# A change to a kernel

A Trainium2 kernel in Tile for eight cores. Each change is traced through the code before it is run; then its result is given, and at the end why.

## The inputs

From the reference program:

~~~python
kernel_name = 'mk_prb_d1_jaxref_r4_5e4d83'
~~~

The reference program's inputs, by name, type and shape, before any split over the cores:

~~~text
L0_attn_x: bfloat16 [2, 1024, 512]
L0_attn_Wq: bfloat16 [512, 512]
L0_attn_Wk: bfloat16 [512, 512]
L0_attn_Wv: bfloat16 [512, 512]
L0_attn_Wg: bfloat16 [512, 512]
L0_attn_Wo: bfloat16 [512, 512]
L0_attn_gamma: bfloat16 [512]
L0_attn_beta: bfloat16 [512]
L0_ffn_up_kernel: bfloat16 [512, 2048]
L0_ffn_up_bias: bfloat16 [2048]
L0_ffn_down_kernel: bfloat16 [2048, 512]
L0_ffn_down_bias: bfloat16 [512]
~~~

## The kernel

This version passes the check below. Parts that the changes do not touch are left out, as marked.

~~~python
import concourse.bass as bass
import concourse.tile as tile
from concourse import mybir
BF = mybir.dt.bfloat16
F32 = mybir.dt.float32
I16 = mybir.dt.int16
A = mybir.AluOpType
ACT = mybir.ActivationFunctionType
X = mybir.AxisListType.X
D = 512
EPS = 1e-5
_CORES8 = ("core_a", "core_b", "hbm")
def input_shard_spec():
    head = (("core_b", "hbm"), None)
    return {
        "L0_attn_Wq": head,
        "L0_attn_Wk": head,
        "L0_attn_Wv": head,
        "L0_attn_Wg": head,
        "L0_ffn_up_kernel": (None, _CORES8),
        "L0_ffn_down_kernel": (_CORES8, None),
    }
def kernel(tc: tile.TileContext, ins: dict, outs: list) -> None:
# ... lines 24 to 26 left out
    V, S, P, T = nc.vector, nc.scalar, nc.gpsimd, nc.tensor
# ... lines 28 to 31 left out
    ):
        def mk(shape, dt, name):
            return sb.tile(shape, dt, name=name)
        wup = mk([128, 8, 1024], BF, "wup")
        wdn = mk([128, 2, 8, 512], BF, "wdn")
# ... lines 37 to 42 left out
        ) as cc:
# ... lines 44 to 49 left out
            for nm in ("g", "v", "k", "q"):
                wn[nm] = mk([128, 512], BF, "wn_" + nm)
            def load_w(eng, nm):
                eng.dma_start(out=wn[nm][:], in_=ins["L0_attn_W" + nm][:, :])
            xb = mk([128, 8, 512], BF, "xb")
            def load_x(n0, n1):
                nc.sync.dma_start(
                    out=xb[:, n0:n1, :],
                    in_=x[bass.ds(bidx, 1), 128 * n0:128 * n1, :].rearrange("o (n p) d -> p (o n) d", p=128),
                )
# ... lines 60 to 84 left out
            L = mk([128, 4, 32], BF, "Lmat")
# ... lines 86 to 101 left out
            H = mk([128, 8], BF, "Hmat")
# ... lines 103 to 126 left out
            M = [mk([128, 32, 17], F32, f"M{i}") for i in range(2)]
            Ts = [mk([128, 32, 17], BF, f"T{i}") for i in range(2)]
            for i in range(2):
                V.memset(dfull[i][:, :, 16:17], 0.0)
                V.memset(M[i][:, :, 16:17], 0.0)
            def quant(pq, wt, G, tag):
                am = mk([128, G, 4], F32, tag + "am")
                g = G // len(pq)
                for k, part in enumerate(pq):
                    V.tensor_reduce(out=am[:, g * k:g * k + g], in_=part, axis=X, op=A.max, apply_absolute_value=True)
                    yield
                ab = mk([128, G, 4], BF, tag + "ab")
                V.tensor_scalar(out=ab[:], in0=am[:], scalar1=1e-30, scalar2=None, op0=A.max)
                yield
                sc4 = mk([128, G, 4], BF, tag + "sc4")
                V.tensor_scalar(out=sc4[:].bitcast(I16), in0=ab[:].bitcast(I16), scalar1=0x7F80, scalar2=None,
                                op0=A.bitwise_and)
                yield
                inv = mk([128, G, 4], BF, tag + "inv")
                V.tensor_scalar(out=inv[:].bitcast(I16), in0=sc4[:].bitcast(I16), scalar1=-1, scalar2=0x7F00 + 0x100,
                                op0=A.mult, op1=A.add)
                yield
                def over_rows(t):
                    return t[:].unsqueeze(2).to_broadcast([128, G, 32, 4])
                xs = mk([128, G, 32, 4], BF, tag + "xs")
                V.tensor_tensor(out=xs[:], in0=wt, in1=over_rows(inv), op=A.mult)
                yield
                pe = mk([128, G, 32, 4], BF, tag + "pe")
                V.tensor_scalar(out=pe[:].bitcast(I16), in0=xs[:].bitcast(I16), scalar1=0x7F80, scalar2=None,
                                op0=A.bitwise_and)
                yield
                V.tensor_scalar(out=xs[:].bitcast(I16), in0=xs[:].bitcast(I16), scalar1=1, scalar2=None,
                                op0=A.bitwise_or)
                yield
                V.tensor_scalar(out=pe[:], in0=pe[:], scalar1=1.0, scalar2=96.0, op0=A.max, op1=A.mult)
                yield
                V.tensor_tensor(out=xs[:], in0=xs[:], in1=pe[:], op=A.add)
                yield
                V.tensor_tensor(out=xs[:], in0=xs[:], in1=pe[:], op=A.subtract)
                yield
                V.tensor_scalar(out=xs[:], in0=xs[:], scalar1=6.0, scalar2=-6.0, op0=A.min, op1=A.max)
                yield
                sc = mk([128, G, 4], BF, tag + "sc")
                V.tensor_scalar(out=sc[:], in0=sc4[:], scalar1=0.25, scalar2=None, op0=A.mult)
                yield
                qf = mk([128, G, 128], BF, tag + "qf")
                V.tensor_tensor(out=qf[:].rearrange("p g (j b) -> p g j b", j=32), in0=xs[:],
                                in1=over_rows(sc), op=A.mult)
                yield qf
            def steps(g, n):
                for _ in range(n):
                    r = next(g)
                return r
            def evac(eng, out, in_):
                return S.copy(out=out, in_=in_) if eng is S else eng.tensor_copy(out, in_)
            wT = mk([128, 4, 4, 128], BF, "wT")
# ... lines 183 to 199 left out
            psum = {}
            def w_mean(nm):
                junk = mk([128, 512], BF, "junk" + nm)
                sm = mk([128, 1], F32, "wsum" + nm)
                S.activation(out=junk[:], in_=wn[nm][:], func=ACT.Copy, accum_out=sm[:])
                mean[nm] = mk([128, 1], BF, "wnm" + nm)
                S.activation(out=mean[nm][:], in_=sm[:], func=ACT.Copy, scale=-1.0 / D)
            def w_transpose(nm):
                p_w = pw.tile([128, 4, 128], F32, name="p_w", tag="w")
# ... lines 209 to 211 left out
                psum["w" + nm] = p_w
            def w_evac(nm):
                S.activation(out=wT[:, :, wT_at[nm], :], in_=psum["w" + nm][:], func=ACT.Copy,
                             scale=-1.0 if nm == "g" else 1.0)
            def x_transpose(n):
                p_x = pt.tile([128, 4, 128], BF, name="p_x", tag="tr")
                for kt in range(4):
                    T.transpose(p_x[:, kt, :], xb[:, n, 128 * kt:128 * kt + 128], ident[:])
                psum["x", n] = p_x
            def x_evac(n, eng):
                evac(eng, xT[:, :, 128 * n:128 * n + 128], psum["x", n][:])
            def gram(n0):
                p_gm = pw.tile([128, 2, 129], F32, name="p_gm", tag="w")
                for i in range(2):
                    for kt in range(4):
                        xs = xT[:, kt, 128 * (n0 + i):128 * (n0 + i) + 128]
                        T.matmul(p_gm[:, i, 0:128], lhsT=xs, rhs=xs, start=kt == 0, stop=kt == 3)
                    for kt in range(4):
                        xs = xT[:, kt, 128 * (n0 + i):128 * (n0 + i) + 128]
                        T.matmul(p_gm[:, i, 128:129], lhsT=xs, rhs=onesm[:, 0:1], start=kt == 0, stop=kt == 3)
                psum["gm", n0] = p_gm
            def gram_read(n0):
                for i in range(2):
                    n = n0 + i
                    dj = mk([128, 128], F32, f"dj{n}")
                    V.scalar_tensor_tensor(out=dj[:], in0=psum["gm", n0][:, i, 0:128], scalar=1.0 / D, in1=ident[:],
                                           op0=A.mult, op1=A.mult, accum_out=ss[:, n:n + 1])
                V.tensor_copy(sx[:, n0:n0 + 2], psum["gm", n0][:, :, 128])
            def halves(hf):
                return slice(512 * hf, 512 * hf + 512), slice(4 * hf, 4 * hf + 4)
            def rstd():
                V.scalar_tensor_tensor(out=m2[:], in0=sx[:], scalar=1.0 / (D * D), in1=sx[:], op0=A.mult, op1=A.mult)
                V.scalar_tensor_tensor(out=ss[:], in0=ss[:], scalar=EPS, in1=m2[:], op0=A.add, op1=A.subtract)
                lv = mk([128, 8], F32, "lv")
                S.activation(out=lv[:], in_=ss[:], func=ACT.Ln)
                S.activation(out=rs[:], in_=lv[:], func=ACT.Exp, scale=-0.5)
                V.scalar_tensor_tensor(out=rs2[:], in0=rs[:], scalar=32.0 ** -0.5, in1=rs[:], op0=A.mult, op1=A.mult)
            def vg(n0):
                p_vg = pm.tile([128, 2, 256], F32, name="p_vg", tag="mm")
                for i in range(2):
                    n = n0 + i
                    for kt in range(4):
                        T.matmul(p_vg[:, i, :], lhsT=xT[:, kt, 128 * n:128 * n + 128],
                                 rhs=wT[:, kt, 2:4, :].rearrange("p a b -> p (a b)"), start=kt == 0, stop=kt == 3)
                psum["vg", n0] = p_vg
            def vg_read(n0):
                p_vg = psum["vg", n0]
                for i in range(2):
                    n = n0 + i
                    S.activation(out=ez[:, n, :], in_=p_vg[:, i, 128:256], func=ACT.Exp, scale=rs[:, n:n + 1])
                for i in range(2):
                    n = n0 + i
                    V.tensor_scalar(out=vt[:, n, :], in0=p_vg[:, i, 0:128], scalar1=rs2[:, n:n + 1], scalar2=None,
                                    op0=A.mult)
            def gate_clamp(hf):
                _, n4 = halves(hf)
                V.tensor_scalar(out=ez[:, n4, :], in0=ez[:, n4, :], scalar1=1e18, scalar2=None, op0=A.min)
            def gate(hf):
                _, n4 = halves(hf)
                S.activation(out=gt[:, n4, :], in_=ez[:, n4, :], func=ACT.Ln, bias=1.0)
            def decay(hf):
                p_b = pm.tile([128, 512], F32, name="p_b", tag="mm")
                for i in range(4):
                    T.matmul(p_b[:, 128 * i:128 * i + 128], lhsT=gt[:, 4 * hf + i, :],
                             rhs=L[:].rearrange("p a b -> p (a b)"), start=True, stop=True)
                p_h = pt.tile([128, 4, 8], F32, name="p_h", tag="tr")
                for i in range(4):
                    T.matmul(p_h[:, i, :], lhsT=gt[:, 4 * hf + i, :], rhs=H[:], start=True, stop=True)
                psum["b", hf] = p_b
                psum["h", hf] = p_h
            def decay_read(hf):
                sl, _ = halves(hf)
                S.activation(out=en[:, sl], in_=psum["b", hf][:], func=ACT.Exp, scale=1.0)
                S.activation(out=ep[:, sl], in_=psum["b", hf][:], func=ACT.Exp, scale=-1.0)
            def half_sums(hf):
                V.tensor_copy(hs[:, 32 * hf:32 * hf + 32], psum["h", hf][:].rearrange("p a b -> p (a b)"))
            def qk(nm, hf):
                sl, _ = halves(hf)
                pool, tag = {("k", 0): (pw, "w"), ("q", 0): (pw, "w"), ("k", 1): (pm, "mm"), ("q", 1): (pt, "tr")}[nm, hf]
                p_qk = pool.tile([128, 512], F32, name="p_qk", tag=tag)
                for kt in range(4):
                    T.matmul(p_qk[:], lhsT=wT[:, kt, wT_at[nm], :], rhs=xT[:, kt, sl], start=kt == 0, stop=kt == 3)
                psum[nm, hf] = p_qk
            def qk_read(nm, hf):
                sl, _ = halves(hf)
                dst, e = (k1, en) if nm == "k" else (q1, ep)
                V.scalar_tensor_tensor(out=dst[:, sl], in0=e[:, sl], scalar=1e30, in1=psum[nm, hf][:],
                                       op0=A.min, op1=A.mult)
            def k_transpose(hf):
                p_kt = pt.tile([128, 4, 128], BF, name="p_kt", tag="tr")
                for i in range(4):
                    n = 4 * hf + i
                    T.transpose(p_kt[:, i, :], k1[:, 128 * n:128 * n + 128], ident[:])
                psum["kt", hf] = p_kt
            def k_evac(hf):
                _, n4 = halves(hf)
                S.copy(out=kt_[:, n4, :], in_=psum["kt", hf][:])
            mvo = mk([128, 2, 2], F32, "mvo")
            rso = mk([128, 2], F32, "rso")
            r2 = mk([128, 2], F32, "r2")
            xnT = mk([128, 4, 256], BF, "xnT")
            def own_stats():
                for t in range(2):
                    st = mk([128, 6], F32, f"sto{t}")
                    V.bn_stats(out=st[:], in_=xo[:, t, :])
                    V.bn_aggr(out=mvo[:, t, :], in_=st[:])
                veo = mk([128, 2], F32, "veo")
                V.tensor_scalar(out=veo[:], in0=mvo[:, :, 1], scalar1=EPS, scalar2=None, op0=A.add)
                P.tensor_tensor(out=rso[:], in0=veo[:], in1=nhalf[:], op=A.pow)
                P.tensor_tensor(out=r2[:], in0=rso[:], in1=rso[:], op=A.mult)
            xn = [mk([128, 4, 32, 4], BF, f"xn{t}") for t in range(2)]
            def own_norm(t):
                V.tensor_scalar(out=xn[t][:], in0=xo[:, t, :].rearrange("p (k b j) -> p k j b", j=32, b=4),
                                scalar1=mvo[:, t, 0:1], scalar2=rso[:, t:t + 1], op0=A.subtract, op1=A.mult)
            def own_transpose(t):
                p_x = pt.tile([128, 4, 128], BF, name="p_xn", tag="tr")
                for i in range(4):
                    T.transpose(p_x[:, i, :], xn[t][:, i].rearrange("p a b -> p (a b)"), ident[:])
                psum["xn", t] = p_x
            def own_evac(t, eng):
                evac(eng, xnT[:, :, 128 * t:128 * t + 128], psum["xn", t][:])
            ub = mk([128, 16], F32, "ub")
            gf = mk([128, 4], F32, "gf")
            gb = mk([128, 4, 2], BF, "gb")
            woT = mk([128, 4, 512], BF, "woT")
            wgT = mk([128, 4, 512], BF, "wgT")
            ubp = mk([8, 2, 32, 4], BF, "ubp")
            def vectors():
                V.tensor_copy(ubp[:], ubr[:].rearrange("p (h b j) -> p h j b", j=32, b=4))
                p_g = pt.tile([128, 24], BF, name="p_g", tag="tr")
                for fh in range(2):
                    T.transpose(p_g[:, 8 * fh:8 * fh + 8], ubp[:, fh].rearrange("p a b -> p (a b)"), ident[0:8, 0:8])
                T.transpose(p_g[:, 16:24], gbr[:], ident[0:8, 0:8])
                V.tensor_copy(ub[:], p_g[:, 0:16])
                V.tensor_copy(gf[:], p_g[:, 16:20])
                V.tensor_copy(gb[:].rearrange("p c t -> p t c"), p_g[:, 16:24].rearrange("p (t c) -> p t c", t=2))
            def wo_transpose(ot):
                p_w = pt.tile([128, 4, 128], BF, name="p_wo", tag="tr")
                for ct in range(4):
                    T.transpose(p_w[:, ct, :], wo_n[:, ot, 128 * ct:128 * ct + 128], ident[:])
                psum["wo", ot] = p_w
            def wo_evac(ot, eng):
                evac(eng, woT[:, :, 128 * ot:128 * ot + 128], psum["wo", ot][:])
            def wo_gamma():
                for ct in range(4):
                    V.tensor_scalar(out=wgT[:, ct, :], in0=woT[:, ct, :], scalar1=gf[:, ct:ct + 1], scalar2=None,
                                    op0=A.mult)
            def wo_rows():
                p_c = pm.tile([2, 512], F32, name="p_c", tag="mm")
                for ct in range(4):
                    T.matmul(p_c[:], lhsT=gb[:, ct, :], rhs=woT[:, ct, :], start=ct == 0, stop=ct == 3)
                V.tensor_copy(cb[0:2, :], p_c[:])
            hT = mk([128, 16, 256], BF, "hT")
            def up(ft):
                r, fh = ft // 2, ft % 2
                p_u = pm.tile([128, 256], F32, name="p_u", tag="mm")
                for i in range(4):
                    o = i * 256 + fh * 128
                    T.matmul(p_u[:], lhsT=wup[:, r, o:o + 128], rhs=xnT[:, i, :], start=i == 0, stop=i == 3)
                S.activation(out=hT[:, ft, :], in_=p_u[:], func=ACT.Gelu_apprx_tanh,
                             bias=ub[:, 8 * fh + r:8 * fh + r + 1])
            warm = mk([128, 512], BF, "warm")
            with tc.manual_schedule(engines={mybir.EngineType.PE, mybir.EngineType.DVE, mybir.EngineType.Activation}):
                with tc.psum_pool(name="pw", bufs=2) as pw, tc.psum_pool(name="pq", bufs=2) as pq:
                    p_dummy = pm.tile([128, 512], F32, name="p_dummy", tag="mm")
                    def spin(n):
                        for _ in range(n):
                            T.matmul(p_dummy[:], lhsT=warm[:, 0:128], rhs=warm[:], start=True, stop=True)
# ... lines 380 to 383 left out
                    for nh in range(2):
                        p_up = pq.tile([128, 4, 128], BF, name="p_up", tag="q")
# ... lines 386 to 390 left out
                    def up_copy(nh):
                        S.copy(out=wt_up[:, 4 * nh:4 * nh + 4].rearrange("p g j b -> p g b j"), in_=up_src[nh])
# ... lines 393 to 425 left out
                    p_dn = pq.tile([128, 8, 128], BF, name="p_dn", tag="q")
                    dn_src = p_dn[:].rearrange("p g (b j) -> p g b j", j=32)
                    for dq in range(4):
                        for fh in range(2):
                            T.transpose(p_dn[:, 2 * dq + fh, :], dn_n[:, fh, 128 * dq:128 * dq + 128], ident[:])
                    qd = [quant([dn_src[:, 4 * ch:4 * ch + 4]], wt_dn[:, 4 * ch:4 * ch + 4], 4, f"d{ch}")
                          for ch in range(2)]
                    gram(0)
                    x_transpose(6)
# ... lines 435 to 444 left out
                    for i in range(2):
                        pb = (pq, pt)[i].tile([128, 2, 256], BF, name="pb_up", tag=("q", "tr")[i])
# ... lines 447 to 455 left out
                    upq = mk([128, 4, 2, 32, 4], BF, "upq")
                    def up_pack(i, eng):
                        for k in range(2):
                            evac(eng, upq[:, 2 * i + k].rearrange("p h j b -> p h b j"),
                                 pb_up[i][:, k].rearrange("p (h b j) -> p h b j", j=32, h=2))
                    up_pack(0, S)
                    up_pack(1, V)
                    inc_u = cc.remote_dma_broadcast_einops(
                        wup[:], upq[:].rearrange("p i h j b -> p (i h j b)"), remote_sem=cc.sems[0],
                        repeat="R p c -> S p R c")
                    cc.wait_inc(cc.sems[0], inc_u, acquire=[wup[:]])
                    gram_read(4)
                    gram_read(6)
                    rstd()
                    qk("k", 0)
                    steps(qd[0], 2)
                    vg_read(0)
                    vg(4)
                    vg_read(2)
                    vg(6)
                    gate_clamp(0)
                    qk("q", 0)
                    vg_read(4)
                    gate(0)
                    vg_read(6)
                    gate_clamp(1)
                    decay(0)
                    decay_read(0)
                    gate(1)
                    steps(qd[1], 2)
                    half_sums(0)
                    decay(1)
                    steps(qd[0], 2)
                    steps(qd[1], 2)
                    qk_read("k", 0)
                    for ch in range(2):
                        S.copy(out=wt_dn[:, 4 * ch:4 * ch + 4].rearrange("p g j b -> p g b j"),
                               in_=dn_src[:, 4 * ch:4 * ch + 4])
                    qk_read("q", 0)
                    k_transpose(0)
                    k_evac(0)
                y = [mk([128, 8, 2, 32], BF, f"y{i}") for i in range(2)]
                with tc.psum_pool(name="pg", bufs=1) as pg:
                    GL = pg.tile([128, 4, 2, 8, 32], F32, name="GL")
                    def chunks(hf):
                        for c in range(16 * hf, 16 * hf + 16):
                            for h in range(4):
                                yield c, c // 4, c % 4, slice(32 * (c % 4), 32 * (c % 4) + 32), slice(32 * h, 32 * h + 32), h
                    def state_decay(hf):
                        hv = hs[:, 32 * hf:32 * hf + 32].rearrange("p (c t) -> p c t", t=2)
                        ds = mk([128, 16], F32, f"ds{hf}")
                        if hf == 0:
                            V.tensor_tensor(out=ds[:, 0:15], in0=hv[:, 0:15, 1], in1=hv[:, 1:16, 0], op=A.add)
                            V.tensor_copy(ds[:, 15:16], hv[:, 15, 1:2])
                        else:
                            V.tensor_tensor(out=ds[:, 1:16], in0=hv[:, 0:15, 1], in1=hv[:, 1:16, 0], op=A.add)
                            V.tensor_copy(ds[:, 0:1], hv[:, 0, 0:1])
                        dd = mk([128, 16], F32, f"dd{hf}")
                        S.activation(out=dd[:], in_=ds[:], func=ACT.Exp, scale=-1.0)
                        P.tensor_copy(dfull[hf][:, :, 0:16], dd[:].unsqueeze(1).to_broadcast([128, 32, 16]))
                    def after(ins, done):
                        tc.add_manual_dep(ins.ins, done.ins.name, mybir.DependencyInfo(
                            mybir.DependencyClass.Sync, mybir.DependencyReason.DATA),
                            reason="row tiles of one bank in turn")
                    def scores(hf, done=()):
                        done = list(done)
                        for c, n, s, sp, hp, h in chunks(hf):
                            cs = slice(32 * c, 32 * c + 32)
                            m = T.matmul(GL[sp, h, 0, n, :], lhsT=k1[hp, cs], rhs=q1[hp, cs], start=True, stop=True)
                            if n == 4 * hf:
                                for d in done:
                                    after(m, d)
                    def states(hf):
                        for c, n, s, sp, hp, h in chunks(hf):
                            T.matmul(GL[hp, s, 1, n, :], lhsT=kt_[sp, n, hp], rhs=vt[sp, n, hp], start=True, stop=True)
                    def states_read(hf):
                        if hf == 0:
                            S.copy(out=M[0][:, :, 0:16].rearrange("p v (n s) -> p s n v", s=4), in_=GL[:, :, 1, 0:4])
                        else:
                            o = M[1][:, :, 1:17].rearrange("p v (n s) -> p s n v", s=4)
                            S.copy(out=o[:, 0:3], in_=GL[:, 0:3, 1, 4:8])
                            S.copy(out=o[:, 3, 0:3], in_=GL[:, 3, 1, 4:7])
                    def scan(hf):
                        if hf:
                            V.tensor_copy(M[1][:, :, 0], Ts[0][:, :, 15])
                        V.tensor_tensor_scan(out=Ts[hf][:].rearrange("p a b -> p (a b)"),
                                             data0=M[hf][:].rearrange("p a b -> p (a b)"),
                                             data1=dfull[hf][:].rearrange("p a b -> p (a b)"), initial=0.0,
                                             op0=A.add, op1=A.mult)
                    def mask(hf):
                        n4 = slice(4 * hf, 4 * hf + 4)
                        V.copy_predicated(Asb[:, :, n4], cmask[:, 0:4].unsqueeze(1).to_broadcast([128, 4, 4, 32]),
                                          GL[:, :, 0, n4])
                    def intra(hf):
                        for c, n, s, sp, hp, h in chunks(hf):
                            T.matmul(GL[hp, s, 0, n, :], lhsT=vt[sp, n, hp], rhs=Asb[sp, h, n, :],
                                     start=n == 4 * hf, stop=False)
                        p_k = pt.tile([1, 1], F32, name="p_k", tag="tr")
                        tc.keep_in_program_order(
                            T.matmul(p_k[:], lhsT=onesm[:, 0:1], rhs=onesm[:, 0:1], start=True, stop=True))
                        mark = mk([1, 1], F32, f"mark{hf}")
                        return S.copy(out=mark[:], in_=p_k[:])
                    def inter(hf, marked):
                        for c, n, s, sp, hp, h in chunks(hf):
                            if c == 0:
                                continue
                            st = Ts[0][hp, :, c - 1] if hf == 0 else Ts[1][hp, :, c - 16]
                            m = T.matmul(GL[hp, s, 0, n, :], lhsT=st, rhs=q1[hp, 32 * c:32 * c + 32], start=False,
                                         stop=n == 4 * hf + 3)
                            if c - 16 * hf <= 4:
                                after(m, marked)
                    def y_read(hf):
                        n4 = slice(4 * hf, 4 * hf + 4)
                        for i, eng in ((0, S), (1, V)):
                            done = evac(eng, y[i][:, n4].rearrange("p n s t -> p s n t"), GL[:, 2 * i:2 * i + 2, 0, n4])
                            yield done
                    state_decay(0)
                    qk("k", 1)
                    scores(0)
                    states(0)
                    decay_read(1)
                    half_sums(1)
                    state_decay(1)
                    own_stats()
                    states_read(0)
                    mask(0)
                    qk("q", 1)
                    qk_read("k", 1)
                    scan(0)
                    k_transpose(1)
                    m0 = intra(0)
                    qk_read("q", 1)
                    k_evac(1)
                    own_norm(0)
                    own_norm(1)
                    inter(0, m0)
                    own_transpose(0)
                    own_transpose(1)
                    scores(1, y_read(0))
                    states(1)
                    states_read(1)
                    mask(1)
                    scan(1)
                    own_evac(0, S)
                    own_evac(1, V)
                    vectors()
                    up(0)
                    up(1)
                    m1 = intra(1)
                    up(2)
                    up(3)
                    inter(1, m1)
                    steps(qd[0], 8)
                    d_qf = [steps(qd[0], 1), None]
                    list(y_read(1))
                inc_y = 0
                for i in range(2):
                    inc_y += cc.remote_dma_broadcast_einops(
                        yr[:, :, 64 * i:64 * i + 64], y[i][:].rearrange("p n s t -> p (n s t)"),
                        remote_sem=cc.sems[3], rearrange="R p (S t) -> S p R t")
                cc.wait_inc(cc.sems[3], inc_y, acquire=[yr[:]])
                with tc.psum_pool(name="po", bufs=1) as po:
                    dnq = [mk([128, 512], BF, f"dnq{ch}") for ch in range(2)]
                    inc_d = [None, None]
                    def dn_send(ch):
                        pb = pt.tile([128, 2, 256], BF, name="pb_dn", tag="tr")
                        for fh in range(2):
                            for dq in range(2):
                                T.transpose(pb[:, fh, 128 * dq:128 * dq + 128], d_qf[ch][:, 2 * dq + fh, :], ident[:])
                        S.copy(out=dnq[ch][:], in_=pb[:].rearrange("p a b -> p (a b)"))
                        inc_d[ch] = cc.remote_dma_broadcast_einops(wdn[:, ch], dnq[ch][:], remote_sem=cc.sems[1 + ch],
                                                                   repeat="R p c -> S p R c")
                    dn_send(0)
                    up(4)
                    d_qf[1] = steps(qd[1], 9)
                    up(5)
                    up(6)
                    dn_send(1)
                    for ot in range(4):
                        wo_transpose(ot)
                        wo_evac(ot, S)
                        up(7 + ot)
                    wo_gamma()
                    wo_rows()
                    ysq = mk([128, 8, 128], BF, "ysq")
                    V.tensor_tensor(out=ysq[:], in0=yr[:], in1=yr[:], op=A.mult)
                    up(11)
                    p_m = pt.tile([1, 256], F32, name="p_m", tag="tr")
                    p_s = pt.tile([128, 2, 2], F32, name="p_s", tag="tr")
                    for t in range(2):
# ... lines 646 to 658 left out
                    V.tensor_tensor(out=var[:], in0=var[:], in1=r2[:], op=A.mult)
                    V.tensor_scalar(out=var[:], in0=var[:], scalar1=EPS, scalar2=None, op0=A.add)
                    ry = mk([128, 2], F32, "ry")
                    P.tensor_tensor(out=ry[:], in0=var[:], in1=nhalf[:], op=A.pow)
                    V.tensor_tensor(out=ry[:], in0=ry[:], in1=rso[:], op=A.mult)
                    for ft in range(12, 16):
                        up(ft)
                    att = mk([128, 2, 512], F32, "att")
                    for t in range(2):
                        p_o = po.tile([128, 512], F32, name=f"p_o{t}")
# ... lines 669 to 674 left out
                    p_d = [po.tile([128, 512], F32, name=f"p_d{t}") for t in range(2)]
                    for ch in range(2):
                        cc.wait_inc(cc.sems[1 + ch], inc_d[ch], acquire=[wdn[:, ch]])
                        cs = slice(256 * ch, 256 * ch + 256)
                        for t in range(2):
# ... lines 680 to 687 left out
                            inc_o = cc.remote_dma_broadcast_einops(gath[:, :, t, cs], res[:, t, cs],
                                                                   remote_sem=cc.sems[4 + k], repeat="R p c -> S p R c")
                            cc.wait_inc(cc.sems[4 + k], inc_o, acquire=[gath[:, :, t, cs]])
                            nc.sync.dma_start(out=out[t, :, cs].rearrange("(r p) d -> p r d", p=128),
                                              in_=gath[:, :, t, cs])
~~~

## The check

Each version is built for the chip and then run in the instruction-level simulator with its race detector on. The run must end, and the outputs must be finite and agree with the reference within bounds. A version can fail by a data race, a semaphore race, a deadlock, NaN or inf, wrong values, a read of memory that it has not written, or a refusal by the build. The simulator fills memory that was never written with NaN and refuses most reads of bytes that still belong to an earlier tile. Tile gives a tile its slot at its first write; tiles of one tag take their slots in the order in which the code first writes them, while other ready work may be reordered; a deadlock over slots is found when the kernel is built.

## Change 1, to the kernel above

~~~diff
--- before.py
+++ after.py
@@ -129,48 +129,48 @@
             for i in range(2):
                 V.memset(dfull[i][:, :, 16:17], 0.0)
                 V.memset(M[i][:, :, 16:17], 0.0)
-            def quant(pq, wt, G, tag):
+            def quant(pq, wt, G, tag, E=V):
                 am = mk([128, G, 4], F32, tag + "am")
                 g = G // len(pq)
                 for k, part in enumerate(pq):
                     V.tensor_reduce(out=am[:, g * k:g * k + g], in_=part, axis=X, op=A.max, apply_absolute_value=True)
                     yield
                 ab = mk([128, G, 4], BF, tag + "ab")
-                V.tensor_scalar(out=ab[:], in0=am[:], scalar1=1e-30, scalar2=None, op0=A.max)
+                E.tensor_scalar(out=ab[:], in0=am[:], scalar1=1e-30, scalar2=None, op0=A.max)
                 yield
                 sc4 = mk([128, G, 4], BF, tag + "sc4")
-                V.tensor_scalar(out=sc4[:].bitcast(I16), in0=ab[:].bitcast(I16), scalar1=0x7F80, scalar2=None,
+                E.tensor_scalar(out=sc4[:].bitcast(I16), in0=ab[:].bitcast(I16), scalar1=0x7F80, scalar2=None,
                                 op0=A.bitwise_and)
                 yield
                 inv = mk([128, G, 4], BF, tag + "inv")
-                V.tensor_scalar(out=inv[:].bitcast(I16), in0=sc4[:].bitcast(I16), scalar1=-1, scalar2=0x7F00 + 0x100,
+                E.tensor_scalar(out=inv[:].bitcast(I16), in0=sc4[:].bitcast(I16), scalar1=-1, scalar2=0x7F00 + 0x100,
                                 op0=A.mult, op1=A.add)
                 yield
                 def over_rows(t):
                     return t[:].unsqueeze(2).to_broadcast([128, G, 32, 4])
                 xs = mk([128, G, 32, 4], BF, tag + "xs")
-                V.tensor_tensor(out=xs[:], in0=wt, in1=over_rows(inv), op=A.mult)
+                E.tensor_tensor(out=xs[:], in0=wt, in1=over_rows(inv), op=A.mult)
                 yield
                 pe = mk([128, G, 32, 4], BF, tag + "pe")
-                V.tensor_scalar(out=pe[:].bitcast(I16), in0=xs[:].bitcast(I16), scalar1=0x7F80, scalar2=None,
+                E.tensor_scalar(out=pe[:].bitcast(I16), in0=xs[:].bitcast(I16), scalar1=0x7F80, scalar2=None,
                                 op0=A.bitwise_and)
                 yield
-                V.tensor_scalar(out=xs[:].bitcast(I16), in0=xs[:].bitcast(I16), scalar1=1, scalar2=None,
+                E.tensor_scalar(out=xs[:].bitcast(I16), in0=xs[:].bitcast(I16), scalar1=1, scalar2=None,
                                 op0=A.bitwise_or)
                 yield
-                V.tensor_scalar(out=pe[:], in0=pe[:], scalar1=1.0, scalar2=96.0, op0=A.max, op1=A.mult)
-                yield
-                V.tensor_tensor(out=xs[:], in0=xs[:], in1=pe[:], op=A.add)
-                yield
-                V.tensor_tensor(out=xs[:], in0=xs[:], in1=pe[:], op=A.subtract)
-                yield
-                V.tensor_scalar(out=xs[:], in0=xs[:], scalar1=6.0, scalar2=-6.0, op0=A.min, op1=A.max)
+                E.tensor_scalar(out=pe[:], in0=pe[:], scalar1=1.0, scalar2=96.0, op0=A.max, op1=A.mult)
+                yield
+                E.tensor_tensor(out=xs[:], in0=xs[:], in1=pe[:], op=A.add)
+                yield
+                E.tensor_tensor(out=xs[:], in0=xs[:], in1=pe[:], op=A.subtract)
+                yield
+                E.tensor_scalar(out=xs[:], in0=xs[:], scalar1=6.0, scalar2=-6.0, op0=A.min, op1=A.max)
                 yield
                 sc = mk([128, G, 4], BF, tag + "sc")
-                V.tensor_scalar(out=sc[:], in0=sc4[:], scalar1=0.25, scalar2=None, op0=A.mult)
+                E.tensor_scalar(out=sc[:], in0=sc4[:], scalar1=0.25, scalar2=None, op0=A.mult)
                 yield
                 qf = mk([128, G, 128], BF, tag + "qf")
-                V.tensor_tensor(out=qf[:].rearrange("p g (j b) -> p g j b", j=32), in0=xs[:],
+                E.tensor_tensor(out=qf[:].rearrange("p g (j b) -> p g j b", j=32), in0=xs[:],
                                 in1=over_rows(sc), op=A.mult)
                 yield qf
             def steps(g, n):
@@ -285,9 +285,21 @@
                 S.activation(out=ep[:, sl], in_=psum["b", hf][:], func=ACT.Exp, scale=-1.0)
             def half_sums(hf):
                 V.tensor_copy(hs[:, 32 * hf:32 * hf + 32], psum["h", hf][:].rearrange("p a b -> p (a b)"))
+            def state_decay(hf):
+                hv = hs[:, 32 * hf:32 * hf + 32].rearrange("p (c t) -> p c t", t=2)
+                ds = mk([128, 16], F32, f"ds{hf}")
+                if hf == 0:
+                    V.tensor_tensor(out=ds[:, 0:15], in0=hv[:, 0:15, 1], in1=hv[:, 1:16, 0], op=A.add)
+                    V.tensor_copy(ds[:, 15:16], hv[:, 15, 1:2])
+                else:
+                    V.tensor_tensor(out=ds[:, 1:16], in0=hv[:, 0:15, 1], in1=hv[:, 1:16, 0], op=A.add)
+                    V.tensor_copy(ds[:, 0:1], hv[:, 0, 0:1])
+                dd = mk([128, 16], F32, f"dd{hf}")
+                S.activation(out=dd[:], in_=ds[:], func=ACT.Exp, scale=-1.0)
+                P.tensor_copy(dfull[hf][:, :, 0:16], dd[:].unsqueeze(1).to_broadcast([128, 32, 16]))
             def qk(nm, hf):
                 sl, _ = halves(hf)
-                pool, tag = {("k", 0): (pw, "w"), ("q", 0): (pw, "w"), ("k", 1): (pm, "mm"), ("q", 1): (pt, "tr")}[nm, hf]
+                pool, tag = {("k", 0): (pw, "w"), ("q", 0): (pw, "w"), ("k", 1): (pq, "q"), ("q", 1): (pq, "q")}[nm, hf]
                 p_qk = pool.tile([128, 512], F32, name="p_qk", tag=tag)
                 for kt in range(4):
                     T.matmul(p_qk[:], lhsT=wT[:, kt, wT_at[nm], :], rhs=xT[:, kt, sl], start=kt == 0, stop=kt == 3)
@@ -310,19 +322,24 @@
             rso = mk([128, 2], F32, "rso")
             r2 = mk([128, 2], F32, "r2")
             xnT = mk([128, 4, 256], BF, "xnT")
+            so = mk([128, 2, 2], F32, "so")
+            def own_sums():
+                for t in range(2):
+                    for k, func in enumerate((ACT.Copy, ACT.Square)):
+                        junk = mk([128, 512], BF, f"junko{t}{k}")
+                        S.activation(out=junk[:], in_=xo[:, t, :], func=func, accum_out=so[:, k, t:t + 1])
             def own_stats():
-                for t in range(2):
-                    st = mk([128, 6], F32, f"sto{t}")
-                    V.bn_stats(out=st[:], in_=xo[:, t, :])
-                    V.bn_aggr(out=mvo[:, t, :], in_=st[:])
+                P.tensor_scalar(out=mvo[:], in0=so[:], scalar1=1.0 / D, scalar2=None, op0=A.mult)
                 veo = mk([128, 2], F32, "veo")
-                V.tensor_scalar(out=veo[:], in0=mvo[:, :, 1], scalar1=EPS, scalar2=None, op0=A.add)
+                P.tensor_tensor(out=veo[:], in0=mvo[:, 0, :], in1=mvo[:, 0, :], op=A.mult)
+                P.tensor_tensor(out=veo[:], in0=mvo[:, 1, :], in1=veo[:], op=A.subtract)
+                P.tensor_scalar(out=veo[:], in0=veo[:], scalar1=EPS, scalar2=None, op0=A.add)
                 P.tensor_tensor(out=rso[:], in0=veo[:], in1=nhalf[:], op=A.pow)
                 P.tensor_tensor(out=r2[:], in0=rso[:], in1=rso[:], op=A.mult)
             xn = [mk([128, 4, 32, 4], BF, f"xn{t}") for t in range(2)]
             def own_norm(t):
-                V.tensor_scalar(out=xn[t][:], in0=xo[:, t, :].rearrange("p (k b j) -> p k j b", j=32, b=4),
-                                scalar1=mvo[:, t, 0:1], scalar2=rso[:, t:t + 1], op0=A.subtract, op1=A.mult)
+                P.tensor_scalar(out=xn[t][:], in0=xo[:, t, :].rearrange("p (k b j) -> p k j b", j=32, b=4),
+                                scalar1=mvo[:, 0, t:t + 1], scalar2=rso[:, t:t + 1], op0=A.subtract, op1=A.mult)
             def own_transpose(t):
                 p_x = pt.tile([128, 4, 128], BF, name="p_xn", tag="tr")
                 for i in range(4):
@@ -337,7 +354,7 @@
             wgT = mk([128, 4, 512], BF, "wgT")
             ubp = mk([8, 2, 32, 4], BF, "ubp")
             def vectors():
-                V.tensor_copy(ubp[:], ubr[:].rearrange("p (h b j) -> p h j b", j=32, b=4))
+                P.tensor_copy(ubp[:], ubr[:].rearrange("p (h b j) -> p h j b", j=32, b=4))
                 p_g = pt.tile([128, 24], BF, name="p_g", tag="tr")
                 for fh in range(2):
                     T.transpose(p_g[:, 8 * fh:8 * fh + 8], ubp[:, fh].rearrange("p a b -> p (a b)"), ident[0:8, 0:8])
@@ -354,7 +371,7 @@
                 evac(eng, woT[:, :, 128 * ot:128 * ot + 128], psum["wo", ot][:])
             def wo_gamma():
                 for ct in range(4):
-                    V.tensor_scalar(out=wgT[:, ct, :], in0=woT[:, ct, :], scalar1=gf[:, ct:ct + 1], scalar2=None,
+                    P.tensor_scalar(out=wgT[:, ct, :], in0=woT[:, ct, :], scalar1=gf[:, ct:ct + 1], scalar2=None,
                                     op0=A.mult)
             def wo_rows():
                 p_c = pm.tile([2, 512], F32, name="p_c", tag="mm")
@@ -362,16 +379,29 @@
                     T.matmul(p_c[:], lhsT=gb[:, ct, :], rhs=woT[:, ct, :], start=ct == 0, stop=ct == 3)
                 V.tensor_copy(cb[0:2, :], p_c[:])
             hT = mk([128, 16, 256], BF, "hT")
-            def up(ft):
-                r, fh = ft // 2, ft % 2
-                p_u = pm.tile([128, 256], F32, name="p_u", tag="mm")
-                for i in range(4):
-                    o = i * 256 + fh * 128
-                    T.matmul(p_u[:], lhsT=wup[:, r, o:o + 128], rhs=xnT[:, i, :], start=i == 0, stop=i == 3)
-                S.activation(out=hT[:, ft, :], in_=p_u[:], func=ACT.Gelu_apprx_tanh,
-                             bias=ub[:, 8 * fh + r:8 * fh + r + 1])
+            def up(r):
+                p_u = pm.tile([128, 2, 256], F32, name="p_u", tag="mm")
+                for fh in range(2):
+                    for i in range(4):
+                        o = i * 256 + fh * 128
+                        T.matmul(p_u[:, fh, :], lhsT=wup[:, r, o:o + 128], rhs=xnT[:, i, :], start=i == 0, stop=i == 3)
+                psum["u", r] = p_u
+            def gelu(r):
+                for fh in range(2):
+                    S.activation(out=hT[:, 2 * r + fh, :], in_=psum["u", r][:, fh, :], func=ACT.Gelu_apprx_tanh,
+                                 bias=ub[:, 8 * fh + r:8 * fh + r + 1])
+            dnq = [mk([128, 512], BF, f"dnq{ch}") for ch in range(2)]
+            inc_d = [None, None]
+            def dn_send(ch):
+                pb = pt.tile([128, 2, 256], BF, name="pb_dn", tag="tr")
+                for fh in range(2):
+                    for dq in range(2):
+                        T.transpose(pb[:, fh, 128 * dq:128 * dq + 128], d_qf[ch][:, 2 * dq + fh, :], ident[:])
+                S.copy(out=dnq[ch][:], in_=pb[:].rearrange("p a b -> p (a b)"))
+                inc_d[ch] = cc.remote_dma_broadcast_einops(wdn[:, ch], dnq[ch][:], remote_sem=cc.sems[1 + ch],
+                                                           repeat="R p c -> S p R c")
             warm = mk([128, 512], BF, "warm")
-            with tc.manual_schedule(engines={mybir.EngineType.PE, mybir.EngineType.DVE, mybir.EngineType.Activation}):
+            with tc.manual_schedule(engines={mybir.EngineType.PE, mybir.EngineType.DVE, mybir.EngineType.Activation, mybir.EngineType.Pool}):
                 with tc.psum_pool(name="pw", bufs=2) as pw, tc.psum_pool(name="pq", bufs=2) as pq:
                     p_dummy = pm.tile([128, 512], F32, name="p_dummy", tag="mm")
                     def spin(n):
@@ -428,7 +458,7 @@
                     for dq in range(4):
                         for fh in range(2):
                             T.transpose(p_dn[:, 2 * dq + fh, :], dn_n[:, fh, 128 * dq:128 * dq + 128], ident[:])
-                    qd = [quant([dn_src[:, 4 * ch:4 * ch + 4]], wt_dn[:, 4 * ch:4 * ch + 4], 4, f"d{ch}")
+                    qd = [quant([dn_src[:, 4 * ch:4 * ch + 4]], wt_dn[:, 4 * ch:4 * ch + 4], 4, f"d{ch}", (V, P)[ch])
                           for ch in range(2)]
                     gram(0)
                     x_transpose(6)
@@ -464,36 +494,51 @@
                         wup[:], upq[:].rearrange("p i h j b -> p (i h j b)"), remote_sem=cc.sems[0],
                         repeat="R p c -> S p R c")
                     cc.wait_inc(cc.sems[0], inc_u, acquire=[wup[:]])
+                    own_sums()
+                    own_stats()
                     gram_read(4)
                     gram_read(6)
                     rstd()
                     qk("k", 0)
-                    steps(qd[0], 2)
+                    steps(qd[0], 1)
                     vg_read(0)
                     vg(4)
                     vg_read(2)
                     vg(6)
+                    for ch in range(2):
+                        S.copy(out=wt_dn[:, 4 * ch:4 * ch + 4].rearrange("p g j b -> p g b j"),
+                               in_=dn_src[:, 4 * ch:4 * ch + 4])
                     gate_clamp(0)
-                    qk("q", 0)
+                    steps(qd[1], 1)
+                    own_norm(0)
+                    own_norm(1)
+                    steps(qd[0], 3)
                     vg_read(4)
                     gate(0)
+                    qk("q", 0)
                     vg_read(6)
                     gate_clamp(1)
                     decay(0)
-                    decay_read(0)
+                    S.activation(out=en[:, 0:512], in_=psum["b", 0][:], func=ACT.Exp, scale=1.0)
                     gate(1)
-                    steps(qd[1], 2)
+                    qk("k", 1)
+                    qk_read("k", 0)
+                    S.activation(out=ep[:, 0:512], in_=psum["b", 0][:], func=ACT.Exp, scale=-1.0)
+                    decay(1)
                     half_sums(0)
-                    decay(1)
-                    steps(qd[0], 2)
-                    steps(qd[1], 2)
-                    qk_read("k", 0)
-                    for ch in range(2):
-                        S.copy(out=wt_dn[:, 4 * ch:4 * ch + 4].rearrange("p g j b -> p g b j"),
-                               in_=dn_src[:, 4 * ch:4 * ch + 4])
+                    decay_read(1)
+                    k_transpose(0)
+                    qk("q", 1)
                     qk_read("q", 0)
-                    k_transpose(0)
+                    half_sums(1)
+                    state_decay(0)
+                    state_decay(1)
                     k_evac(0)
+                    steps(qd[1], 12 - 1)
+                    qk_read("k", 1)
+                    qk_read("q", 1)
+                    own_transpose(0)
+                    own_transpose(1)
                 y = [mk([128, 8, 2, 32], BF, f"y{i}") for i in range(2)]
                 with tc.psum_pool(name="pg", bufs=1) as pg:
                     GL = pg.tile([128, 4, 2, 8, 32], F32, name="GL")
@@ -501,18 +546,6 @@
                         for c in range(16 * hf, 16 * hf + 16):
                             for h in range(4):
                                 yield c, c // 4, c % 4, slice(32 * (c % 4), 32 * (c % 4) + 32), slice(32 * h, 32 * h + 32), h
-                    def state_decay(hf):
-                        hv = hs[:, 32 * hf:32 * hf + 32].rearrange("p (c t) -> p c t", t=2)
-                        ds = mk([128, 16], F32, f"ds{hf}")
-                        if hf == 0:
-                            V.tensor_tensor(out=ds[:, 0:15], in0=hv[:, 0:15, 1], in1=hv[:, 1:16, 0], op=A.add)
-                            V.tensor_copy(ds[:, 15:16], hv[:, 15, 1:2])
-                        else:
-                            V.tensor_tensor(out=ds[:, 1:16], in0=hv[:, 0:15, 1], in1=hv[:, 1:16, 0], op=A.add)
-                            V.tensor_copy(ds[:, 0:1], hv[:, 0, 0:1])
-                        dd = mk([128, 16], F32, f"dd{hf}")
-                        S.activation(out=dd[:], in_=ds[:], func=ACT.Exp, scale=-1.0)
-                        P.tensor_copy(dfull[hf][:, :, 0:16], dd[:].unsqueeze(1).to_broadcast([128, 32, 16]))
                     def after(ins, done):
                         tc.add_manual_dep(ins.ins, done.ins.name, mybir.DependencyInfo(
                             mybir.DependencyClass.Sync, mybir.DependencyReason.DATA),
@@ -549,11 +582,12 @@
                     def intra(hf):
                         for c, n, s, sp, hp, h in chunks(hf):
                             T.matmul(GL[hp, s, 0, n, :], lhsT=vt[sp, n, hp], rhs=Asb[sp, h, n, :],
-                                     start=n == 4 * hf, stop=False)
+                                     start=n == 0, stop=False)
+                    def marker():
                         p_k = pt.tile([1, 1], F32, name="p_k", tag="tr")
                         tc.keep_in_program_order(
                             T.matmul(p_k[:], lhsT=onesm[:, 0:1], rhs=onesm[:, 0:1], start=True, stop=True))
-                        mark = mk([1, 1], F32, f"mark{hf}")
+                        mark = mk([1, 1], F32, "mark")
                         return S.copy(out=mark[:], in_=p_k[:])
                     def inter(hf, marked):
                         for c, n, s, sp, hp, h in chunks(hf):
@@ -561,53 +595,43 @@
                                 continue
                             st = Ts[0][hp, :, c - 1] if hf == 0 else Ts[1][hp, :, c - 16]
                             m = T.matmul(GL[hp, s, 0, n, :], lhsT=st, rhs=q1[hp, 32 * c:32 * c + 32], start=False,
-                                         stop=n == 4 * hf + 3)
-                            if c - 16 * hf <= 4:
+                                         stop=n == 7)
+                            if c <= 4:
                                 after(m, marked)
-                    def y_read(hf):
-                        n4 = slice(4 * hf, 4 * hf + 4)
+                    def y_read():
                         for i, eng in ((0, S), (1, V)):
-                            done = evac(eng, y[i][:, n4].rearrange("p n s t -> p s n t"), GL[:, 2 * i:2 * i + 2, 0, n4])
-                            yield done
-                    state_decay(0)
-                    qk("k", 1)
+                            evac(eng, y[i][:].rearrange("p n s t -> p s n t"), GL[:, 2 * i:2 * i + 2, 0, :])
                     scores(0)
                     states(0)
-                    decay_read(1)
-                    half_sums(1)
-                    state_decay(1)
-                    own_stats()
+                    own_evac(0, V)
+                    own_evac(1, V)
                     states_read(0)
                     mask(0)
-                    qk("q", 1)
-                    qk_read("k", 1)
+                    vectors()
+                    up(0)
+                    k_transpose(1)
+                    k_evac(1)
                     scan(0)
-                    k_transpose(1)
-                    m0 = intra(0)
-                    qk_read("q", 1)
-                    k_evac(1)
-                    own_norm(0)
-                    own_norm(1)
-                    inter(0, m0)
-                    own_transpose(0)
-                    own_transpose(1)
-                    scores(1, y_read(0))
+                    scores(1)
                     states(1)
+                    up(1)
                     states_read(1)
                     mask(1)
+                    gelu(0)
+                    gelu(1)
                     scan(1)
-                    own_evac(0, S)
-                    own_evac(1, V)
-                    vectors()
-                    up(0)
-                    up(1)
-                    m1 = intra(1)
+                    intra(0)
                     up(2)
+                    intra(1)
+                    marked = marker()
+                    gelu(2)
+                    d_qf = [steps(qd[0], 9), steps(qd[1], 1)]
                     up(3)
-                    inter(1, m1)
-                    steps(qd[0], 8)
-                    d_qf = [steps(qd[0], 1), None]
-                    list(y_read(1))
+                    inter(0, marked)
+                    gelu(3)
+                    dn_send(0)
+                    inter(1, marked)
+                    y_read()
                 inc_y = 0
                 for i in range(2):
                     inc_y += cc.remote_dma_broadcast_einops(
@@ -615,31 +639,22 @@
                         remote_sem=cc.sems[3], rearrange="R p (S t) -> S p R t")
                 cc.wait_inc(cc.sems[3], inc_y, acquire=[yr[:]])
                 with tc.psum_pool(name="po", bufs=1) as po:
-                    dnq = [mk([128, 512], BF, f"dnq{ch}") for ch in range(2)]
-                    inc_d = [None, None]
-                    def dn_send(ch):
-                        pb = pt.tile([128, 2, 256], BF, name="pb_dn", tag="tr")
-                        for fh in range(2):
-                            for dq in range(2):
-                                T.transpose(pb[:, fh, 128 * dq:128 * dq + 128], d_qf[ch][:, 2 * dq + fh, :], ident[:])
-                        S.copy(out=dnq[ch][:], in_=pb[:].rearrange("p a b -> p (a b)"))
-                        inc_d[ch] = cc.remote_dma_broadcast_einops(wdn[:, ch], dnq[ch][:], remote_sem=cc.sems[1 + ch],
-                                                                   repeat="R p c -> S p R c")
-                    dn_send(0)
                     up(4)
-                    d_qf[1] = steps(qd[1], 9)
+                    gelu(4)
+                    dn_send(1)
                     up(5)
-                    up(6)
-                    dn_send(1)
+                    gelu(5)
                     for ot in range(4):
                         wo_transpose(ot)
                         wo_evac(ot, S)
-                        up(7 + ot)
+                    up(6)
+                    gelu(6)
                     wo_gamma()
                     wo_rows()
+                    up(7)
+                    gelu(7)
                     ysq = mk([128, 8, 128], BF, "ysq")
                     V.tensor_tensor(out=ysq[:], in0=yr[:], in1=yr[:], op=A.mult)
-                    up(11)
                     p_m = pt.tile([1, 256], F32, name="p_m", tag="tr")
                     p_s = pt.tile([128, 2, 2], F32, name="p_s", tag="tr")
                     for t in range(2):
@@ -661,8 +676,6 @@
                     ry = mk([128, 2], F32, "ry")
                     P.tensor_tensor(out=ry[:], in0=var[:], in1=nhalf[:], op=A.pow)
                     V.tensor_tensor(out=ry[:], in0=ry[:], in1=rso[:], op=A.mult)
-                    for ft in range(12, 16):
-                        up(ft)
                     att = mk([128, 2, 512], F32, "att")
                     for t in range(2):
                         p_o = po.tile([128, 512], F32, name=f"p_o{t}")
~~~

### Trace

1. The hunks in order.
 - `quant` gains `E=V`; all but its `tensor_reduce` use E.
 - `state_decay` moves earlier, unchanged.
 - `qk` for ("k",1) and ("q",1) moves to `pq`, tag "q".
 - `own_sums`/`own_stats` replace bn_stats: new `so`, four `junko` tiles, `mvo` relaid as [stat, t], on Pool.
 - `own_norm`, the `ubp` copy and `wo_gamma` go to Pool.
 - `up(r)` now fills `p_u` [128,2,256]; `gelu(r)` is separate.
 - `dn_send` and `dnq` move up.
 - Pool joins `manual_schedule`.
 - The main sequence is reordered; `qd[1]` gets P.
 - `intra` starts at `n == 0`; there is one `marker`; `inter` stops at `n == 7`; `y_read` reads whole banks.
 - The tail loop over `up` is rewritten.

2. Generator counts. `quant` with one part yields 13 times: reduce 1, ab 2, sc4 3, inv 4, xs 5, pe 6, or 7, max 8, add 9, subtract 10, clip 11, sc 12, qf 13. `qd[0]` takes 1 + 3 + 9 = 13. `qd[1]` takes 1 + 11 + 1 = 13. Both entries of `d_qf` therefore receive `qf`. The first read of `wt_dn` is yield 5, after both `S.copy` lines that write it.

3. Is each Pool operand legal? The Trainium skill says GpSimd cannot touch PSUM. The reduce, which reads `dn_src` in PSUM, stays on V. `am`, `wt_dn`, `xs`, `pe`, `so`, `xo`, `ubr`, `woT` and `gf` are `mk` tiles or used as SBUF operands; the PSUM reads in `vectors` stay on V. The int16 `bitwise_and`, `bitwise_or` and mult/add on Pool are new. The skill does not say that they are refused, nor that they are allowed, so a build risk remains. The rounding in `xs + pe` needs a bf16 write of an fp32 sum, which the output tile still asks for.

4. Statistics. `own_sums` writes `so[:, k, t:t+1]` for k, t in {0,1}, all four columns, as fp32 accumulators. `mvo[:, 0, :]` is the mean and `mvo[:, 1, :]` the mean square. `veo` becomes the mean squared, then E[x²] − mean², then + EPS. `own_norm` reads `mvo[:, 0, t:t+1]`, matching the new layout. The lines left out after `p_s` and around `res` could read `mvo` in its old layout; this cannot be seen. No load of `xo` or write of `nhalf` is printed between the new place and the old one, so the earlier call does not overtake a printed write.

5. Tag "q", two slots. The order of first writes is p_up 0, p_up 1, `p_dn`, `pb_up[0]`, k1, q1. Does k1 wait on something later? The readers of `p_dn` are two reduces and two `S.copy`, all written before `qk("k", 1)`. `pb_up[0]` is read by `up_pack(0, S)`, earlier still. `qk_read("k", 1)` and `qk_read("q", 1)` are inside the `with`, before `pg` opens. No cycle.

6. Tag "tr"; its `bufs` is left out, but GL's four banks and `po`'s four leave at most four for `pm` and `pt`. Taking two: `p_h0`, `p_h1`, `p_kt0`, `p_xn0`, `p_xn1`, `p_g`, `p_kt1`, `p_k`, `pb_dn`. `p_kt0` needs `half_sums(0)`, already written. `p_xn0` needs `half_sums(1)`; `p_xn1` needs `k_evac(0)`; `p_g` needs `own_evac(0, V)`; `p_kt1` needs `own_evac(1, V)`; `p_k` needs the V copies in `vectors`; `pb_dn` needs `k_evac(1)`. Every release precedes the next first write in code order.

7. Tag "mm", two slots: vg(4) after `vg_read(0)`, vg(6) after `vg_read(2)`, `p_b0` after `vg_read(4)`, `p_b1` after `vg_read(6)`, up(0) after both exponentials of `p_b0`, up(1) after `decay_read(1)`, up(2) after `gelu(0)`, up(3) after `gelu(1)`, up(4) after `gelu(2)`, up(6) after `gelu(4)`, `p_c` after `gelu(5)`, up(7) after `gelu(6)`. All hold. The two groups of `p_u` share a bank but run one after the other, so the second `start` clears only bits of finished sums.

8. Row tiles in GL. Each first index is 2·8·32·4 = 2048 B, one bank. `scores` writes bank h from row tile h; `states` and `intra` write bank s from row tile s. So bank b meets only row tile b until `inter`, which writes bank s, quadrant h, from row tile h. Can `inter` meet an unfinished `intra`? The skill states that matmuls complete in program order, and that different row tiles may not share a bank at once. `marker()` follows `intra(1)`, its matmul is kept in program order, and `after(m, marked)` ties c = 1..4 to the copy of `p_k`. Those cover bank 1, 2, 3 and, at c = 4, bank 0. Chunks 5 to 31, `inter(1)` included, stand behind them on the in-order matmul stream. Inside `inter`, different row tiles go to different quadrants of a bank, and the skill's measured error is for one bank × quadrant. Closed.

9. Written bits. Scores and states of both halves precede `intra(0)`. At n = 0, c = 0..3 and h = 0..3 start each of the 16 bank × quadrant pairs once, clearing all columns. n = 1..7 have `start` False on clear bits and overwrite the old scores; `inter` then adds. c = 0 is skipped by `inter`, leaving intra alone there, which is right with no prior state. Were the overwritten scores still needed? `mask(1)` is written before `intra(0)`, and Tile orders same-bank accesses of two engines. Had `scores(1)` come between the intras, the missing restart would matter; it does not.

10. Producers of moved reads. `k_transpose(0)` follows `qk_read("k", 0)`, which follows the `en` line; `qk_read("q", 0)` follows the `ep` line. `state_decay(1)` follows `half_sums(1)`. `k_evac(1)` precedes `states(1)`. `scan(1)` follows `states_read(1)`. `up(0)` follows both `own_evac` calls, and `gelu(0)` follows `vectors()`, which writes `ub`. r = 0..7 with fh = 0, 1 fill all 16 rows of `hT`. The wait for `inc_d[0]` and `inc_d[1]` comes after both `dn_send` calls.

11. Pool in code order: own_stats, own_norm, `dfull` copies, 8 quant operations and so on; each depends only on earlier code. Sends keep a separate semaphore each. How the collective's own instructions behave with Pool held in order is not printed. Added SBUF is about 4 KiB of `junko`; no total can be formed.

12. Forecast: no printed line gives a fault. The riskiest access is `inter` writing GL from other row tiles, closed by `after(m, marked)` behind `marker()`. Residual risks are Pool's int16 bit operations and unseen readers of `mvo`. A pass is expected.

Verdict before the run: it passes the check (chance of passing: 75 in 100).

### Result

The version was refused by the build.

~~~text
AssertionError: tensor_scalar on nc.gpsimd: op0=bitwise_and and op1=bypass must each be one of bypass, add, subtract, mult, max, min, is_equal, is_gt, is_ge, is_le, is_lt, the Pool engine's TENSOR_SCALAR op set (neuron-cc: NCC_IXCG966 "Instruction engine check failed (Pool)"; a bit-vector op pair is a Vector-engine-only form there, NCC_IBIR766). not_equal and the bit-vector ops run on nc.vector.tensor_scalar; divide, pow, mod and abs_max on neither engine's tensor_scalar
~~~

## Trying a fix

The message refuses a `tensor_scalar` on `nc.gpsimd` whose `op0` is `bitwise_and` and whose `op1` is `bypass`. The change binds `E` to `P` for `qd[1]` through `(V, P)[ch]`. After the reduce on `V` and the `max` for `ab`, the third operation, which writes `sc4`, is the first `bitwise_and` on `E`. The later `pe` mask and the `bitwise_or` on `xs` make the same slip. Step 3 left this as a risk. A repair has to issue these three on the Vector engine; the `max`, `min`, `mult` and `add` of the other `tensor_scalar` lines are in the printed Pool set. Giving `qd[1]` wholly back to `V` would also build, but would undo the move; changing three lines keeps it.

~~~diff
--- before.py
+++ after.py
@@ -140,5 +140,5 @@
                 yield
                 sc4 = mk([128, G, 4], BF, tag + "sc4")
-                E.tensor_scalar(out=sc4[:].bitcast(I16), in0=ab[:].bitcast(I16), scalar1=0x7F80, scalar2=None,
+                V.tensor_scalar(out=sc4[:].bitcast(I16), in0=ab[:].bitcast(I16), scalar1=0x7F80, scalar2=None,
                                 op0=A.bitwise_and)
                 yield
@@ -153,8 +153,8 @@
                 yield
                 pe = mk([128, G, 32, 4], BF, tag + "pe")
-                E.tensor_scalar(out=pe[:].bitcast(I16), in0=xs[:].bitcast(I16), scalar1=0x7F80, scalar2=None,
+                V.tensor_scalar(out=pe[:].bitcast(I16), in0=xs[:].bitcast(I16), scalar1=0x7F80, scalar2=None,
                                 op0=A.bitwise_and)
                 yield
-                E.tensor_scalar(out=xs[:].bitcast(I16), in0=xs[:].bitcast(I16), scalar1=1, scalar2=None,
+                V.tensor_scalar(out=xs[:].bitcast(I16), in0=xs[:].bitcast(I16), scalar1=1, scalar2=None,
                                 op0=A.bitwise_or)
                 yield
~~~

No bit operation is left on Pool, and the other Pool `tensor_scalar` lines use only listed operations. The 13 yields and all tiles stay as they were. `qd[1]` now crosses between `V` and `P`, but each operation waits only for earlier code, so no cycle arises and Tile adds the waits. A second fault may have been hidden behind the build error, in the Pool int16 `mult`/`add`, the unseen readers of `mvo` or the held Pool order. A pass is likelier. Chance of passing: 77 in 100.

The patched version passed the check.

The build accepts the patched version and the check passes it; it was not run on a chip. The patch cures the fault. It gives up three of the twelve `qd[1]` operations meant for Pool and adds handoffs between `V` and `P` there; nine stay on Pool. The three lines were tested only together. That `qd[1]` wholly on `V` "would also build" was not run.

## Why change 1 failed

The assertion's text gives the rule: each `op0` and `op1` of a `tensor_scalar` must be in the set of the engine that issues it, and the bit-vector operations are outside Pool's. Operands in SBUF do not lift it. Before the change `quant` had no engine parameter and wrote `V` in each of its lines, so no bit operation could reach Pool.

On a chip. The build refuses this version, so no program exists and nothing reaches a chip.

On a chip. The build refuses this version, so no program exists and nothing reaches a chip.

The trace in hindsight. Step 3 went wrong. It reached the right lines, then left them as "a build risk", and step 12 ranked that below a pass. It tested whether operands lay in PSUM, but did not settle whether each `op0` exists on Pool. The exposure was in the diff: `op0=A.bitwise_and` under `E`, with `(V, P)[ch]`. The exact operation set comes from the message. The Trainium skill, in its page on DVE scalar operands and raw-bit mode, describes the bit operations as a mode of the Vector engine, which should have weighed more. Step 3 also grouped mult/add with the bit operations; the patched version keeps `inv` on Pool and passes.

Step 11's "8 quant operations" is a miscount: with every line but the reduce on `E`, `qd[1]` puts 12 on Pool, 11 of them in `steps(qd[1], 12 - 1)`. Its "Sends keep a separate semaphore each" is false too, since the two `y` sends share `cc.sems[3]`; the change did not touch that. Step 1's "whole banks" is loose: `y_read` reads index 0 of the third axis, half of each bank. Steps 6 and 7 took two "tr" and two "mm" slots: the four banks beside GL allow two each but do not prove it. The yield counts in step 2 hold.

To carry over. When a `tensor_scalar` is issued on Pool, directly or through an engine parameter, check each `op0` and `op1` against Pool's operation set, not only whether the operands lie in SBUF; a bitwise `tensor_scalar` must stay on the Vector engine.
